# A change to a kernel

A Trainium2 kernel in raw Bass. Each change is traced through the code before it is run; then its result is given, and at the end why.

## The inputs

The reference program's inputs, by name, type and shape:

~~~text
x: float32 [2, 512, 1024]
ctx_4096: float32 [2, 1024, 1024]
fside_BxSxS_0: float32 [2, 512, 512]
L1_xattn_W1: float32 [6, 6]
L1_xattn_g1: float32 [6]
L1_xattn_b1: float32 [6]
L1_xattn_W2: float32 [3, 6]
L1_xattn_g2: float32 [3]
L1_xattn_b2: float32 [3]
L1_xattn_W3: float32 [1, 3]
L1_xattn_g3: float32 [1]
L1_xattn_b3: float32 [1]
~~~

## The kernel

This version passes the check below. Parts that the changes do not touch are left out, as marked.

~~~python
from contextlib import ExitStack
import numpy as np
import concourse.bass as bass
from concourse import mybir
F32 = mybir.dt.float32
F32R = mybir.dt.float32r
BF16 = mybir.dt.bfloat16
U32 = mybir.dt.uint32
ALU = mybir.AluOpType
ACT = mybir.ActivationFunctionType
AX_X = mybir.AxisListType.X
P = 128
HALF = 512
K0 = 8
K1 = 30
KP = 32
BLOCKS = 4
# ... lines 18 to 23 left out
def build(nc, x, ctx, fside, W1, g1, b1, W2, g2, b2, W3, g3, b3, out):
    B, N, C = x.shape
    D = ctx.shape[1]
    CT = C // P
    KT = D // P
    NT = N // P
    TILES = B * NT
    NH = N // HALF
    AB = N // P
    CH = 4
    CHUNKS = TILES // CH
    ITS = B * BLOCKS
# ... lines 36 to 38 left out
    U = TILES * K1
    CUTS = (HALF, HALF, HALF, 704)
    PIECES = [((t * P, CUTS[t], 0), (CUTS[t], N, 1)) if t < 4 else ((min(t, 6) * P, N, 1),) for t in range(NT)]
    TURN_IN = {2: {(0, KT - 1): 1}, NT: {}}
    def pieces_done(T):
        return (T // NT) * sum(len(q) for q in PIECES) + sum(len(q) for q in PIECES[:T % NT + 1])
    MIRROR = [[r for r in (range(t + 1, 4), range(max(4, t + 1), NT)) if len(r)] for t in range(NT)]
    def mirrors_done(T):
        return (T // NT) * sum(len(q) for q in MIRROR) + sum(len(q) for q in MIRROR[:T % NT + 1])
    with ExitStack() as st:
        def sb(name, shape, dt):
            return st.enter_context(nc.sbuf_tensor(name, shape, dt))
        def sem(name):
            return st.enter_context(nc.semaphore(name))
        with nc.sbuf_tensor("p_first", [P, KT, N], F32) as p_first:
            pass
        pts_h = sb("pts_h", [P, KT, N], F32R)
        with nc.sbuf_tensor("p_second", [P, KT, N], F32) as p_second:
            pass
        pts_l = sb("pts_l", [P, KT, N], F32R)
        nbr0 = sb("nbr0", [P, NT, N], F32R)
        with nc.sbuf_tensor("scores0", [P, NT, N], F32) as scores0:
            pass
        nbr1 = sb("nbr1", [P, NT, N], F32R)
        nbr = [nbr0, nbr1]
        X = sb("X", [P, B, NT, C], F32)
        with nc.sbuf_tensor("w_raw", [P, 2, CT, C], F32) as w_raw:
            pass
        wT = sb("wT", [P, 2, CT, C], F32R)
        scratch = sb("scratch", [P, 6 * N], F32)
        ident = sb("ident", [P, P], F32)
        ident_b = sb("ident_b", [P, P], BF16)
        mean_mat = sb("mean_mat", [P, P], F32)
        iota_r = sb("iota_r", [P, KP], F32)
        part = sb("part", [P, 1], F32)
# ... lines 74 to 82 stand in the diff
        tab_p = sb("tab_p", [P, 3, B, 3, AB], BF16)
        a_row = sb("a_row", [P, P], BF16)
        prm = sb("prm", [P, 77], F32)
        w_eff = sb("w_eff", [P, 6, 3], F32)
        stat = sb("stat", [P, 64], F32)
        small = sb("small", [P, 64], F32)
        more = sb("more", [P, 4, N], F32)
        p_d = [nc.dram_tensor(f"p_rows{i}", [N, C], F32, kind="Internal").ap() for i in range(B)]
        a_rows = nc.dram_tensor("a_rows", [CHUNKS, P, P], BF16, kind="Internal").ap()
        bank = [st.enter_context(nc.psum_tensor(f"bank{i}", [P, HALF], F32)) for i in range(6)]
        two = st.enter_context(nc.psum_tensor("bank67", [P, 2, HALF], F32))
        bank += [two[:, 0], two[:, 1]]
        x_flat = X[:].rearrange("p b t c -> p (b t c)")
        stage = [x_flat[:, 0:N], more[:, 2, :], more[:, 3, :]]             + [x_flat[:, k * N:(k + 1) * N] for k in range(1, KT - 2)]
        sq_half = [x_flat[:, (NS + b) * N:(NS + b + 1) * N] for b in range(B)]
        SC = 4
        score = [scores0[:, t, :] for t in range(NT)] + [scratch[:, s * N:(s + 1) * N] for s in range(SC)] \
            + [more[:, s, :] for s in range(4)]
        score0 = more[:, 0, :]
        score1 = [scratch[:, 0:SC * N].rearrange("p (s n) -> p s n", s=SC), more]
        adj = scratch[:, SC * N:(SC + 1) * N].bitcast(BF16).rearrange("p (s n) -> p s n", s=2)
        acc = [scratch[:, (SC + 1) * N:(SC + 2) * N], sq_half[1]]
# ... lines 105 to 111 stand in the diff
        r_all = scratch[:, 1500:1756].bitcast(BF16).rearrange("p (t k) -> p t k", t=TILES)
# ... lines 113 to 125 stand in the diff
        GP = 2 * GN
        oa = [scratch[:, 512 + 1024 * i:1536 + 1024 * i].bitcast(BF16).rearrange("p (n a) -> p n a", n=GP)
              for i in range(2)]
        mv = [scratch[:, 2560 + 1024 * i:3584 + 1024 * i].bitcast(BF16)
              .rearrange("p (n i r) -> p n i r", n=GP, i=4) for i in range(2)]
        eq = [scratch[:, 5280 + 256 * i:5536 + 256 * i].bitcast(BF16).rearrange("p (n r) -> p n r", n=GP)
              for i in range(2)]
        iota_a = scratch[:, 4992:5056].bitcast(BF16)
        iota_k = scratch[:, 5056:5072].bitcast(BF16)
        att_flat = [nbr[i][:].rearrange("p m n -> p (m n)") for i in range(2)]
        att_T = [a.rearrange("p (h r t n) -> p h r t n", h=2, r=AB, t=CH) for a in att_flat]
        xT = [(p_h, p_l), (q_h, q_l)]
        AHEAD = 6
        def parts(n):
            m = n % NT
            if n < AHEAD:
# ... lines 142 to 148 stand in the diff
            return len(SUMS.get(it, ()))
        def tiles_gathered(it):
            return sum(gathered(i) for i in range(it))
# ... lines 152 to 163 stand in the diff
        def pair(a):
            return slots(a, 2).rearrange("p (h n) -> p h n", h=2)
        def bn_col(a, n):
            return bank[7][:, U + a:U + a + n]
        s_w = [sem(f"w{i}_loaded") for i in range(2)]
        s_stage = [sem(f"stage_loaded{i}") for i in range(KT)]
# ... lines 170 to 205 left out
        s_sum = [sem(f"rows_landed{i}") for i in range(4)]
        s_own = [sem(f"own_rows_copied{i}") for i in range(4)]
        s_join = sem("sums_joined")
# ... lines 209 to 217 left out
        s_bc = [sem(f"a_broadcast{i}") for i in range(NB)]
# ... lines 219 to 221 left out
        s_look = sem("lookup_done")
# ... lines 223 to 233 left out
        s_h12 = sem("att_high_rounded")
        s_attq = sem("att_parts_ready")
# ... lines 236 to 246 left out
        MLP = {e: n + 1 for n, e in enumerate(
# ... lines 248 to 252 left out
        for T in range(1, NT - 1):
            late, early = (range(6, STEPS), range(5)) if T % 2 == 0 else (range(5, STEPS), range(6))
            FIRST_STEPS += [q for a, b in zip(late, early) for q in ((T, a), (T + 1, b))]
        STEP_LIST = FIRST_STEPS[82:] + [q for n in range(6) for q in ((NT - 1, 5 + n), (NT + n % 2, n // 2))] \
            + [(T, n) for Q in range(NT + 2, TILES, 2) for n in range(3) for T in (Q, Q + 1)] \
            + [(T, n) for Q in range(NT, TILES, 2) for n in range(3, STEPS) for T in (Q, Q + 1)]
        FIRST_STEPS = FIRST_STEPS[:82]
# ... lines 260 to 266 stand in the diff
        W_AT = NT * 4
        ROWS_AT = {30: 0, 33: 1, 36: 2, 44: 3}
        TURN_AT = {g + (2 if c < CHUNKS - 1 else 1): c for g, c in ROWS_AT.items()}
        G0 = max(SEL_AT) + 1
        M0 = G0 + TILES + 2
# ... lines 272 to 275 left out
        def gathered_at(it, m):
            return m + 2 - (NT - gathered(it))
        def turned_bank(it, e):
            return bank[(2 * CT * it + 2 * CT - 3 + e) % 3]
        MIXED = (2, 3, 4, 5, 6, 7, 9, 10, 11, 13)
        FIRST_NEEDS = (1, 1, 2, 3, 4, 5, 8, 8, 9, 12)
        NET_AT = {M0 + i: items for i, items in enumerate(NET)}
        T0 = M0 + len(NET)
        S0 = T0 + 6
        S_END = 2 * (16 * ITS - S0)
        TAIL = 4
        block = st.enter_context(nc.Block())
        def tail_groups(i):
# ... lines 289 to 292 left out
            return range(NG * (c + 1) + TAIL * t, NG * (c + 1) + TAIL * (t + 1)) if c < CHUNKS - 1 else range(0)
        @block.sync
        def _(sp):
            def load_stage(b, k):
                if b:
                    if k < 2:
                        sp.wait_ge(s_sq, k + 1)
                        sp.wait_ge(s_pl0, k + 1)
                    else:
                        sp.wait_ge(s_add[k % 2], k // 2)
                sp.dma_start(stage[k], ctx[b, k * P:(k + 1) * P, :]).then_inc(s_stage[k], 16)
            for k in range(KT):
                load_stage(0, k)
            sp.dma_start(w_raw[:, 1], fside[0].rearrange("(t p) o -> p t o", p=P)).then_inc(s_w[0], 16)
# ... lines 307 to 309 left out
            for w in (W1, g1, b1, W2, g2, b2, W3, g3, b3):
                n = int(np.prod(w.shape))
                flat = w.rearrange("a b -> (a b)") if len(w.shape) == 2 else w
                sp.dma_start(prm[:, off:off + n], flat.unsqueeze(0).to_broadcast([P, n])).then_inc(s_prm, 16)
                off += n
            for b in range(B):
                for j in range(3):
                    sp.dma_start(tab[:, b, j, :], ctx[b, 2 - j, :].rearrange("(a r) -> a r", r=AB)) \
                        .then_inc(s_prm, 16)
                    sp.dma_start(own[:, j, b * NT:(b + 1) * NT],
                                 ctx[b, 2 - j, :].rearrange("(t p) -> p t", p=P),
                                 allow_slow_non_contiguous=True).then_inc(s_prm, 16)
            for i, (t0, t1) in enumerate(((0, 4), (4, 8))):
                sp.wait_ge(s_pl1, KT + 4 + 2 * i)
                sp.dma_start(X[:, 0, t0:t1], x[0].rearrange("(t p) c -> p t c", p=P)[:, t0:t1]).then_inc(s_x[i], 16)
            for i, (t0, t1) in enumerate(((0, 6), (6, 8))):
                sp.wait_ge(s_p1, AHEAD)
                sp.wait_ge(s_v, TILES - 2 if i else NT - 1)
                sp.dma_start(X[:, 1, t0:t1], x[1].rearrange("(t p) c -> p t c", p=P)[:, t0:t1]) \
                    .then_inc(s_x[2 + i], 16)
            sp.wait_ge(s_adjT, TILES)
            sp.wait_ge(s_sel, NT + 4)
            for c in range(CHUNKS):
                if c < CHUNKS - 1:
                    sp.wait_ge(s_ar, c + 1)
                    sp.dma_start(a_rows[c], a_row[:]).then_inc(s_arow, 16)
            def store_p(n):
                it, m = n // NT, n % NT
                sp.wait_ge(s_p32, n + 1)
                sp.dma_start(p_d[it % B][m * P:(m + 1) * P, :], p_second[:, m, 0:HALF]).then_inc(s_pd[m], 16)
                e = m - NT + gathered(it)
# ... lines 341 to 354 stand in the diff
                        sp.wait_ge(s_sel, TILES)
                    if u == 9:
                        sp.wait_ge(s_ar, CHUNKS)
                        sp.dma_start(a_rows[CHUNKS - 1], a_row[:]).then_inc(s_arow, 16)
                    if u == 2 * CH * (CHUNKS - 1):
                        sp.wait_ge(s_arow, 16 * CHUNKS)
                    if u >= NB:
                        sp.wait_ge(s_look, u - NB + 1)
                    k = (t // 2) * KP + (t % 2) * KH
# ... lines 364 to 370 stand in the diff
                for cols in (slice(0, C),) if T < TILES - 1 else (slice(0, C // 2), slice(C // 2, C)):
                    sp.wait_ge(s_fo, T + 1 + (cols.start > 0))
                    sp.dma_start(out[b, t * P:(t + 1) * P, cols], X[:, b, t, cols]).then_inc(s_out, 16)
            sp.wait_ge(s_out, 16 * (TILES + 1))
        @block.gpsimd
        def _(pool):
# ... lines 377 to 393 left out
            def low_part(k, hf):
                cols = slice(hf * HALF, (hf + 1) * HALF)
                pool.wait_ge(s_ph, KT + KT * hf + k + 1)
                pool.tensor_tensor(pts_l[:, k, cols], stage[k][:, cols], pts_h[:, k, cols].bitcast(F32),
                                   ALU.subtract).then_inc(s_pl1, 1)
            def add_norm(T):
# ... lines 400 to 407 left out
                pool.tensor_tensor(score[T], score[T], sq_half[T // NT], ALU.add).then_inc(s_v, 1)
            def add_square(n):
# ... lines 410 to 412 left out
                pool.tensor_tensor(acc[0], acc[0], stage[n], ALU.add).then_inc(s_add[0], 1)
            def diagonal(T):
                pool.wait_ge(s_adj, T + 1)
                diag = adj[:, T % 2, (T % NT) * P:(T % NT + 1) * P]
                pool.tensor_tensor(diag, diag, ident_b[:], ALU.add).then_inc(s_diag, 1)
            def w_low(n):
                t, hi = n % CT, n // CT
                pool.wait_ge(s_wh, n + 1)
                pool.tensor_tensor(wT[:, 1 - hi, t, :], w_raw[:, 1 - hi, t, :], wT[:, hi, t, :].bitcast(F32),
                                   ALU.subtract).then_inc(s_wl, 1)
            def gram_diagonal(T):
                cols = slice((T - NT) * P, (T - NT + 1) * P)
# ... lines 425 to 448 left out
            def p_join(n):
                pool.wait_ge(s_pr, 2 * (n + 1))
                a, b, p = parts(n)
                pool.tensor_tensor(p, a, b, ALU.subtract).then_inc(s_p32, 1)
            def p_low(n):
                it, m = n // NT, n % NT
                pool.wait_ge(s_p0, n + 1)
                if it >= G_FIRST:
                    pool.wait_ge(s_pd[m], 16 * (it - G_FIRST + 1))
                    e = m - NT + gathered(it)
                    if e >= 0:
                        i, count = own_landed(it, e)
                        pool.wait_ge(s_own[i], 16 * count)
                pool.tensor_tensor(p_l[:, m, :], parts(n)[2], p_h[:, m, :].bitcast(F32), ALU.subtract).then_inc(s_p1, 1)
# ... lines 463 to 492 left out
            def tables():
# ... lines 494 to 496 left out
                pool.tensor_tensor(tab_rest[:], tab[:], tab_p[:, 0], ALU.subtract).then_inc(s_tab, 1)
# ... lines 498 to 500 left out
                pool.tensor_tensor(tab_rest[:], tab_rest[:], tab_p[:, 1], ALU.subtract).then_inc(s_tab, 1)
                pool.wait_ge(s_tab, 4)
                pool.tensor_copy(tab_p[:, 2], tab_rest[:]).then_inc(s_tab, 1)
            def gather(it, e, n):
                T = it % B * NT + NT - gathered(it) + e
                i, count = landed(it, e, n)
                if n == 0:
                    pool.wait_ge(s_own[i], 16 * own_landed(it, e)[1])
# ... lines 509 to 519 stand in the diff
                    pool.wait_ge(s_pd[m], 16 * (it - G_FIRST + 1))
                for n in range(K0):
                    for e in range(gathered(it)):
# ... lines 523 to 533 stand in the diff
                for s_ in range(16):
                    g = 16 * it + s_
                    for T in ADJ_AT.get(g, ()):
                        diagonal(T)
                    if g == 3:
                        add_norm(14)
# ... lines 540 to 550 left out
                    if s_ >= NT and it + 1 < ITS:
                        n = 2 * CT * (it + 1) + s_ - NT
                        p_join(n)
                        behind = 2 if it + 1 >= G_FIRST else 1
# ... lines 555 to 560 left out
        def _(act):
            def w_high(n):
                t, hi = n % CT, n // CT
                act.wait_ge(s_w[hi], 16)
                act.copy(wT[:, hi, t, :], w_raw[:, 1 - hi, t, :]).then_inc(s_wh, 1)
            def high_part(k):
                act.wait_ge(s_stage[k], 16)
                act.copy(pts_h[:, k, :], stage[k]).then_inc(s_ph, 1)
            def high_half(k, hf):
                cols = slice(hf * HALF, (hf + 1) * HALF)
# ... lines 571 to 575 left out
                act.copy(pts_h[:, k, cols], stage[k][:, cols]).then_inc(s_ph, 1)
# ... lines 577 to 587 left out
            def gram_out(T):
# ... lines 589 to 592 left out
                for c0, c1, o in PIECES[T % NT]:
                    own0 = max(c0, T % NT * P)
                    act.copy(score[T][:, own0:c1], bank[2 * (T % 2) + o][:, own0 - c0:c1 - c0]).then_inc(s_gc, 1)
            def mirror_out(T):
# ... lines 597 to 600 left out
                for i, r in enumerate(MIRROR[t]):
# ... lines 602 to 606 left out
                    act.copy(tiles, group).then_inc(s_tc, 1)
# ... lines 608 to 679 left out
            def p_high(n):
# ... lines 681 to 683 left out
                act.copy(p_h[:, n % NT, :], parts(n)[2]).then_inc(s_p0, 1)
            def q_high(g):
# ... lines 686 to 690 left out
                act.copy(q_h[:, j, 0:w], bank[g % 3][:, 0:w]).then_inc(s_qh, 1)
            def gathered_q_high(it, e):
                act.wait_ge(s_gt, tiles_gathered(it) + e + 1)
                m = CT - gathered(it) + e
                act.copy(q_h[:, CT:2 * CT, m * P:(m + 1) * P],
                         turned_bank(it, e)[:].rearrange("p (t n) -> p t n", t=CT)).then_inc(s_gqh, 1)
            def a_row_out(c):
# ... lines 698 to 700 left out
                act.copy(a_row[:], bank[6][:, 384:HALF]).then_inc(s_ar, 1)
            def onehot_a(u):
                act.wait_ge(s_bc[u % NB], 16 * (u // NB + 1))
                act.activation(bc[u % NB], bc[u % NB], ACT.Square, bias=minus_part[:, 0:1]).then_inc(s_dist, 1)
                act.wait_ge(s_dist, u // 2 + 1)
                act.activation(bc[u % NB], bc[u % NB], ACT.Relu, bias=1.0, scale=-1.0).then_inc(s_ohs, 1)
# ... lines 707 to 723 left out
            def side(g):
# ... lines 725 to 728 left out
                for T in ADJ_AT.get(g - 2, ()):
# ... lines 730 to 732 left out
                if 0 <= g - G0 < TILES:
# ... lines 734 to 740 left out
                for m in NET_AT.get(g, ()):
# ... lines 742 to 770 left out
                    if m == 46:
                        bn_apply("bn3a", 0, 1)
                    if m == 47:
                        act.wait_ge(s_mlp, MLP["exp"])
                        act.activation(slots(1), slots(0), ACT.Exp).then_inc(s_act, 1)
# ... lines 776 to 783 stand in the diff
                    xT_high(g - 16 * ITS + AB)
            def columns():
                act.wait_ge(s_scT, 1)
                act.copy(aT, bank[6][:].unsqueeze(2).to_broadcast([P, HALF, 2])).then_inc(s_sct, 1)
# ... lines 788 to 798 stand in the diff
                if q == 0:
                    act.wait_ge(s_m, 2 * CT * (ITS - 1))
                elif q == NG:
                    act.wait_ge(s_m, 2 * CT * ITS)
                elif q % NG == 0:
                    act.wait_ge(s_f, CH * (c - 1))
                act.copy(att_flat[c % 2].rearrange("p (x n) -> p x n", n=P)[:, :, (q % NG) * GN:(q % NG + 1) * GN],
                         bank[6 + q % 2][:].rearrange("p (n x) -> p x n", n=GN)).then_inc(s_scc, 1)
            def xT_high(n):
                if n == 0:
                    act.wait_ge(s_m, 2 * CT * ITS)
                    act.wait_ge(s_xu, NT * (ITS - 1))
                if n == NT:
                    act.wait_ge(s_xu, NT * ITS)
                act.copy(xT[n // NT][0][:, n % NT, :], X[:, n // NT, n % NT, :]).then_inc(s_xTh, 1)
# ... lines 814 to 850 left out
            for it in range(ITS):
                for j in range(2 * CT):
                    if 16 * it + j > S0:
                        spread_out(2 * (16 * it + j - S0) - 2)
                    q_high(2 * CT * it + j)
                    side(16 * it + j)
# ... lines 857 to 862 stand in the diff
                        if m:
# ... lines 864 to 871 stand in the diff
            for i in range(CHUNKS * CT):
                if i < AB and len(tail_groups(i)) <= 2:
                    xT_high(AB + i)
                for n, q in enumerate(tail_groups(i)):
                    if n == 2 and i < AB:
# ... lines 877 to 879 left out
        def _(dve):
            chain = [0]
            def link(ins):
                chain[0] += 1
                ins.then_inc(s_link, 1)
                dve.wait_ge(s_link, chain[0])
            def pts_low(k):
                dve.wait_ge(s_ph, k + 1)
                dve.tensor_tensor(pts_l[:, k, :], stage[k], pts_h[:, k, :].bitcast(F32),
                                  ALU.subtract).then_inc(s_pl0, 1)
            top_step = [0]
            after = {}
            def first_scores(b):
                dve.wait_ge(s_gc, pieces_done(b * NT))
                for hf in range(NH):
                    cols = slice(hf * HALF, (hf + 1) * HALF)
                    out = score[NT][:, cols] if b else score0[:, cols]
# ... lines 897 to 900 left out
                    dve.scalar_tensor_tensor(out, bank[4 + hf][:], -0.5 * P, score[b * NT][:, cols], ALU.mult,
                                             ALU.add).then_inc(s_v0, 1)
# ... lines 903 to 934 left out
            for k in range(KT):
                pts_low(k)
                if k >= 3 and k % 2:
# ... lines 938 to 940 left out
                    dve.tensor_tensor(acc[1], acc[1], stage[k], ALU.add).then_inc(s_add[1], 1)
# ... lines 942 to 944 left out
            def q_low(g):
# ... lines 946 to 948 left out
                dve.tensor_tensor(q_l[:, j, 0:w], bank[g % 3][:, 0:w], q_h[:, j, 0:w].bitcast(F32),
                                  ALU.subtract).then_inc(s_ql, 1)
            def gathered_q_low(it, e):
                m = CT - gathered(it) + e
                dve.wait_ge(s_gqh, tiles_gathered(it) + e + 1)
                dve.tensor_tensor(q_l[:, CT:2 * CT, m * P:(m + 1) * P],
                                  turned_bank(it, e)[:].rearrange("p (t n) -> p t n", t=CT),
                                  q_h[:, CT:2 * CT, m * P:(m + 1) * P].bitcast(F32),
                                  ALU.subtract).then_inc(s_gql, 1)
            def x_update(g):
                dst = X[:, g // NT % B, g % NT, :]
                dve.wait_ge(s_wm, g + 1)
                dve.scalar_tensor_tensor(dst, bank[3 + g % 3][:], 1.0 / (K0 + 1.0), dst,
                                         ALU.mult, ALU.add).then_inc(s_xu, 1)
# ... lines 963 to 972 left out
            def onehot_a(u):
                dve.wait_ge(s_bc[u % NB], 16 * (u // NB + 1))
                dve.tensor_scalar(bc[u % NB], bc[u % NB], part[:, 0:1], None, ALU.is_equal) \
                    .then_inc(s_oh, 1)
            def pick_r(u):
# ... lines 978 to 981 left out
                dve.wait_ge(s_look, u + 1)
                dve.tensor_tensor(pick, bank[6 + u % 2][:, 0:3 * KH * AB]
                                  .rearrange("p (k j r) -> p k j r", k=KH, j=3),
                                  oh_r.unsqueeze(2).to_broadcast([P, KH, 3, AB]), ALU.mult).then_inc(s_pick, 1)
# ... lines 986 to 997 left out
            def mix(n, c, dst, src, w, first=True, last=True):
                acc = tmp[:, c % 2]
                for j, a in enumerate(src):
# ... lines 1001 to 1004 left out
                    elif last:
                        dve.scalar_tensor_tensor(slots(dst), slots(a), w(j), acc, ALU.mult,
                                                 ALU.add).then_inc(s_mix, 1)
# ... lines 1008 to 1010 left out
            def bn_partial(first, n, some, last):
# ... lines 1012 to 1022 left out
                dve.tensor_tensor(stat[:, n:2 * n], t, both[:, 1], ALU.add).then_inc(s_bnin, 1)
            def bn_variance(layer, n):
# ... lines 1025 to 1029 left out
                dve.tensor_scalar(stat[:, 34:34 + n], stat[:, 34:34 + n], EPS_BN, None,
                                  ALU.add).then_inc(s_mlp, 1)
            def bn_coefficients(n, gain, bias, ev):
# ... lines 1033 to 1042 left out
                dve.tensor_tensor(stat[:, 58:58 + n], prm[:, bias:bias + n], t,
                                  ALU.subtract).then_inc(s_mlp, 1)
# ... lines 1045 to 1055 left out
            def network(n):
# ... lines 1057 to 1115 left out
                if n == 14:
                    ts(tmp, Y, 0.0, ALU.is_ge, 2.0, ALU.mult)
                    dve.scalar_tensor_tensor(A, tmp, -1.0, A, ALU.add, ALU.mult).then_inc(s_mix, 1)
# ... lines 1119 to 1154 left out
                if n == 47:
                    leaky(0, 1, "bn3a")
                    link(dve.tensor_reduce(small[:, 0:TILES], grid(0), AX_X, ALU.max))
                    dve.tensor_tensor(grid(0), grid(0), small[:, 0:TILES].unsqueeze(2)
                                      .to_broadcast([P, TILES, K1]), ALU.subtract).then_inc(s_mlp, 1)
                if n == 48:
                    dve.wait_ge(s_act, DONE["exp"])
                    link(dve.tensor_reduce(small[:, 16:16 + TILES], grid(1), AX_X, ALU.add))
                    link(dve.reciprocal(small[:, 32:32 + TILES], small[:, 16:16 + TILES]))
                    link(dve.memset(att32[:, :, K1:KP], 0.0))
# ... lines 1165 to 1193 stand in the diff
                    return dve.tensor_tensor(
                        out.rearrange("p n (x y) -> p n x y", y=2),
                        col[:, n0:n0 + GP].unsqueeze(2).to_broadcast([P, GP, m // 2, 2]),
                        row.rearrange("p (x y) -> p x y", y=2).unsqueeze(1).to_broadcast([P, GP, m // 2, 2]),
                        ALU.is_equal)
                against(eq[h % 2], rT, iota_k, KP).then_inc(s_eq, 1)
                against(oa[h % 2], aT, iota_a, P).then_inc(s_oa, 1)
                dve.wait_ge(s_eq, h + 1)
                dve.tensor_tensor(mv[h % 2].rearrange("p n i (x y) -> p n i x y", y=2),
                                  eq[h % 2].rearrange("p n (x y) -> p n x y", y=2).unsqueeze(2)
                                  .to_broadcast([P, GP, 4, KP // 2, 2]),
                                  att_q[:, n0:n0 + GP].unsqueeze(3).to_broadcast([P, GP, 4, KP // 2, 2]),
                                  ALU.mult).then_inc(s_mv, 1)
            def xT_low(n):
                dve.wait_ge(s_xTh, n + 1)
                hi, lo = xT[n // NT]
                dve.tensor_tensor(lo[:, n % NT, :], X[:, n // NT, n % NT, :], hi[:, n % NT, :].bitcast(F32),
                                  ALU.subtract).then_inc(s_xTl, 1)
            def side(g):
                for T, n in SEL_AT.get(g, ()):
# ... lines 1214 to 1216 left out
                if 0 <= g - G0 < TILES:
                    onehot_a(2 * (g - G0))
                for u in (2 * (g - G0) - 4, 2 * (g - G0) - 3):
                    if 0 <= u < 2 * TILES:
                        pick_r(u)
                for m in NET_AT.get(g, ()):
                    network(m)
# ... lines 1224 to 1231 stand in the diff
                    xT_low(g - 16 * ITS + AB - 1)
            for it in range(ITS):
                for j in range(2 * CT):
                    side(16 * it + j)
                    q_low(2 * CT * it + j)
                for m in range(NT):
                    side(16 * it + NT + m)
                    if 0 <= gathered_at(it, m) < gathered(it):
                        gathered_q_low(it, gathered_at(it, m))
                    x_update(NT * it + m)
            def result(i):
                dst = X[:, i // NT, i % NT, :]
                dve.wait_ge(s_f, i + 1)
                if i < TILES - 1:
                    dve.tensor_tensor(dst, bank[i % 3][:], dst, ALU.add).then_inc(s_fo, 1)
                    return
                for hf in range(2):
                    cols = slice(hf * C // 2, (hf + 1) * C // 2)
                    dve.wait_ge(s_f, TILES + hf)
                    dve.tensor_tensor(dst[:, cols], bank[(0, 3)[hf]][:, cols], dst[:, cols], ALU.add).then_inc(s_fo, 1)
            xT_low(AB - 1)
            for i in range(CHUNKS * CT):
                for n, q in enumerate(tail_groups(i)):
# ... lines 1255 to 1264 left out
            result(CHUNKS * CT - 1)
        @block.tensor
        def _(pe):
            def norms(b):
# ... lines 1269 to 1271 left out
                sums = acc if b == 0 else [diag_g]
                for hf in range(NH):
                    if b:
                        pe.wait_ge(s_dg, NT // 2 * (hf + 1))
                        pe.wait_ge(s_tc, mirrors_done(TILES - 1))
                    for i, a in enumerate(sums):
                        mm = pe.matmul(bank[4 + hf][:], mean_mat[:], a[:, hf * HALF:(hf + 1) * HALF],
                                       start=(i == 0), stop=(i == len(sums) - 1))
# ... lines 1280 to 1296 left out
            def ready(k, c0):
                pe.wait_ge(s_pl1, (0 if c0 < HALF else KT) + k + 1)
            def product(T, k, c0, c1, o):
                t = T % NT
                rows, cols = slice(t * P, (t + 1) * P), slice(c0, c1)
# ... lines 1302 to 1387 left out
            def wp(g):
                it, m = g // NT, g % NT
                hf, cols = m // CT, slice(m % CT * P, (m % CT + 1) * P)
# ... lines 1391 to 1399 left out
                else:
                    pe.wait_ge(s_gc, pieces_done(TILES - 1))
                if m >= NT - gathered(it):
                    pe.wait_ge(s_gql, tiles_gathered(it) + m - NT + gathered(it) + 1)
# ... lines 1404 to 1410 left out
            def turn_gathered(it, e):
                of = SUMS[it][e]
                if len(of) > 1:
                    pe.wait_ge(s_join, joined(it, e))
                else:
                    i, count = landed(it, e, K0 - 1)
                    pe.wait_ge(s_sum[i], 16 * count)
# ... lines 1418 to 1422 left out
            def turn_a(c):
# ... lines 1424 to 1426 left out
                else:
                    pe.wait_ge(s_nbr, TILES)
                pe.transpose(bank[6][:, 384:HALF], a_f, ident[:]).then_inc(s_aT, 1)
            def lookup(u):
# ... lines 1431 to 1435 left out
                pe.wait_ge(s_ar, CHUNKS)
                b = u // (2 * NT)
                for k in range(KH):
                    for i in range(3):
                        mm = pe.matmul(bank[6 + u % 2][:, k * 3 * AB:(k + 1) * 3 * AB],
                                       bc[u % NB][:, k * P:(k + 1) * P],
                                       tab_p[:, i, b].rearrange("p j r -> p (j r)"),
                                       start=(i == 0), stop=(i == 2))
                mm.then_inc(s_look, 1)
            def bn_sum(layer, n):
                pe.wait_ge(s_bnin, layer)
                pe.matmul(bank[7][:, 480:480 + 2 * n], mean_mat[:], stat[:, 0:2 * n],
                          start=True, stop=True).then_inc(s_bnps, 1)
            def side(g):
                if g == 1:
                    adj_turn(NT - 1)
                for T in ADJ_AT.get(g - 1, ()):
# ... lines 1453 to 1455 left out
                for u in (2 * (g - G0) - 2, 2 * (g - G0) - 1):
                    if 0 <= u < 2 * TILES:
                        lookup(u)
                for m in NET_AT.get(g, ()):
# ... lines 1460 to 1471 left out
            def turn_att():
                pe.wait_ge(s_att, 1)
                for c in range(CHUNKS):
                    mm = pe.transpose(bank[6][:, c * P:(c + 1) * P], a_all[:, c * P:(c + 1) * P], ident[:])
                mm.then_inc(s_scT, 1)
                for c in range(CHUNKS):
                    mm = pe.transpose(bank[7][:, c * P:(c + 1) * P], r4_all[:, c * P:(c + 1) * P], ident[:])
                mm.then_inc(s_scT, 1)
            def turn_weights():
                pe.wait_ge(s_sct, 1)
                for c in range(CHUNKS):
                    mm = pe.transpose(bank[6][:, c * P:(c + 1) * P],
                                      att32[:, CH * c:CH * (c + 1), :].rearrange("p t k -> p (t k)"), ident[:])
                mm.then_inc(s_scT, 1)
            def spread(q):
# ... lines 1487 to 1493 stand in the diff
                    for i in range(2):
                        m = (q % 2) * GN + n
                        mm = pe.matmul(bank[6 + q % 2][:, n * 2 * KP:(n + 1) * 2 * KP], oa[q // 2 % 2][:, m],
                                       mv[q // 2 % 2][:, m, 2 * i:2 * i + 2].rearrange("p h r -> p (h r)"),
                                       start=(i == 0), stop=(i == 1))
                mm.then_inc(s_sc, 1)
            for it in range(ITS):
# ... lines 1501 to 1508 left out
                for m in range(NT):
                    if 16 * it + NT + m > S0:
                        spread(2 * (16 * it + NT + m - S0) - 2)
                    if 0 <= gathered_at(it, m) < gathered(it):
                        turn_gathered(it, gathered_at(it, m))
                    wp(NT * it + m)
                    side(16 * it + NT + m)
            def attend(i):
# ... lines 1517 to 1523 left out
                o = bank[i % 3][:]
                if i == TILES - 1:
# ... lines 1526 to 1537 left out
            def last_attend(b, c, t):
                for hf in range(2):
                    cols = slice(hf * C // 2, (hf + 1) * C // 2)
                    o = bank[(0, 3)[hf]][:, cols]
# ... lines 1542 to 1569 left out
~~~

## The check

Each version is built for the chip and then run in the instruction-level simulator with its race detector on. The run must end, and the outputs must be finite and agree with the reference within bounds. A version can fail by a data race, a semaphore race, a deadlock, NaN or inf, wrong values, a read of memory that it has not written, or a refusal by the build. The simulator fills memory that was never written with NaN and refuses most reads of bytes that still belong to an earlier tile.

## Change 1, to the kernel above

~~~diff
--- before.py
+++ after.py
@@ -74,9 +74,9 @@
         minus_part = sb("minus_part", [P, 1], F32)
         minus_one = sb("minus_one", [P, 1], F32)
         slot_t = sb("slot_t", [P, 1], F32)
-        att_h12 = sb("att_h12", [P, P], F32R)
         vals = sb("vals", [P, 2, KP], F32)
         idx = sb("idx", [P, TILES, KP], U32)
+        idx_last = sb("idx_last", [P, 2, K0], U32)
         own = sb("own", [P, 3, TILES], F32)
         tab = sb("tab", [P, B, 3, AB], F32)
         tab_rest = sb("tab_rest", [P, B, 3, AB], F32)
@@ -105,7 +105,7 @@
         diag_g = scratch[:, (SC + 1) * N:(SC + 2) * N]
         p_h, p_l = pts_h[:, :, 0:HALF], pts_l[:, :, 0:HALF]
         q_h, q_l = pts_h[:, :, HALF:N], pts_l[:, :, HALF:N]
-        NB = 6
+        NB = 7
         KH = K1 // 2
         near = scratch[:, 0:3 * U].rearrange("p (j t k) -> p j t k", j=3, t=TILES)
         oh_r = scratch[:, 1440:1500].bitcast(BF16).rearrange("p (k r) -> p k r", k=KH)
@@ -113,13 +113,14 @@
         i_u = scratch[:, 1756:1884].bitcast(U32)
         a_f = scratch[:, 1884:2012]
         pick = scratch[:, 2012:2372].rearrange("p (k j r) -> p k j r", k=KH, j=3)
-        bc = [scratch[:, 2372 + 960 * i:3332 + 960 * i].bitcast(BF16) for i in range(3)]             + [more[:, i, 0:960].bitcast(BF16) for i in range(3)]
+        bc = [scratch[:, 2372 + 960 * i:3332 + 960 * i].bitcast(BF16) for i in range(3)]             + [more[:, i, 0:960].bitcast(BF16) for i in range(4)]
         att32 = scratch[:, 2400:2912].rearrange("p (t k) -> p t k", t=TILES)
         a_all = scratch[:, 2912:3424]
         r4_all = scratch[:, 3424:3936]
         i_all = scratch[:, 3936:4448].bitcast(U32)
-        l_tmp = scratch[:, 4864:4992]
-        aT = more[:, 2, 0:HALF].bitcast(BF16).rearrange("p (n y) -> p n y", y=2)
+        att_hi = scratch[:, 2912:3424]
+        l_tmp = scratch[:, 3424:3936]
+        aT = idx[:].rearrange("p t k -> p (t k)").bitcast(BF16).rearrange("p (n y) -> p n y", y=2)
         rT = scratch[:, 0:512].bitcast(BF16).rearrange("p (n y) -> p n y", y=2)
         att_q = more[:, 0:2, :].rearrange("p s n -> p (s n)").bitcast(BF16) \
             .rearrange("p (n i y) -> p n i y", i=4, y=2)
@@ -142,7 +143,7 @@
                 a = x_flat[:, 4 * N + n * HALF:4 * N + (n + 1) * HALF]
                 return a, x_flat[:, 7 * N + n % 2 * HALF:7 * N + (n % 2 + 1) * HALF], a
             return p_first[:, m, 0:HALF], p_second[:, m, 0:HALF], p_second[:, m, 0:HALF]
-        SUMS = {3: ((0,), (1,)), 4: ((0, 1),), 5: ((0, 1),), 6: ((0, 1),), 7: ((0,), (1,))}
+        SUMS = {4: ((0, 1, 2),), 5: ((0, 1, 2),), 6: ((0, 1, 2),), 7: ((0, 1), (2, 3))}
         G_FIRST = min(SUMS)
         sums = [more[:, 3 - i // 2, i % 2 * HALF:(i % 2 + 1) * HALF] for i in range(4)]
         def gathered(it):
@@ -152,12 +153,13 @@
         def landed(it, e, n):
             of = SUMS[it][e]
             i = of[n % len(of)]
-            return i, sum(K0 // len(t) for q in SUMS if q < it for t in SUMS[q] if i in t) + n // len(of) + 1
+            return i, sum(len(range(t.index(i), K0, len(t))) for q in SUMS if q < it for t in SUMS[q] if i in t) \
+                + n // len(of) + 1
         def own_landed(it, e):
             i = SUMS[it][e][0]
             return i, sum(t[0] == i for q in SUMS if q <= it for t in SUMS[q])
         def joined(it, e):
-            return sum(len(t) > 1 for q in SUMS if q < it for t in SUMS[q]) + sum(len(t) > 1 for t in SUMS[it][:e + 1])
+            return sum(len(t) - 1 for q in SUMS if q < it for t in SUMS[q]) + sum(len(t) - 1 for t in SUMS[it][:e + 1])
         def slots(a, n=1):
             return scratch[:, a * U:(a + n) * U]
         tmp = two[:, :, 0:U]
@@ -260,7 +262,7 @@
         STEPS_AT = (2, 3, 2, 3, 2, 3, 2, 2, 2, 2, 1, 2, 2, 1, 2, 1)
         SEL_AT, done = {}, 0
         for g in range(16 * ITS):
-            n = STEPS_AT[g % 16] + (5 if g == 0 else 0)
+            n = STEPS_AT[g % 16] + {0: 4, 1: 1}.get(g, 0)
             if done < len(STEP_LIST):
                 SEL_AT[g], done = STEP_LIST[done:done + n], done + n
         ADJ_AT = {3: (8, 9), 6: (10, 11), 9: (12, 13), 14: (14, 15)}
@@ -341,14 +343,13 @@
                 if e >= 0:
                     if tiles_gathered(it):
                         sp.wait_ge(s_gt, tiles_gathered(it))
+                    else:
+                        sp.wait_ge(s_look, 2 * TILES)
                     i, count = own_landed(it, e)
                     sp.dma_start(sums[i], p_second[:, m, 0:HALF]).then_inc(s_own[i], 16)
-            STORE_AT = {3: range(3), 6: (3, 4), 8: (5,), 10: (6,), 12: (7,)}
             for c in range(CHUNKS):
                 for t in range(2 * CH):
                     u = 2 * CH * c + t
-                    for m in STORE_AT.get(u, ()):
-                        store_p(NT * G_FIRST + m)
                     if u == 0:
                         sp.wait_ge(s_arow, 16 * (CHUNKS - 1))
                     if u == 3:
@@ -364,7 +365,7 @@
                     sp.dma_start(bc[u % NB],
                                  a_rows[c, k:k + KH, :].rearrange("k n -> (k n)").unsqueeze(0)
                                  .to_broadcast([P, KH * P])).then_inc(s_bc[u % NB], 16)
-            for n in range(NT * (G_FIRST + 1), NT * ITS):
+            for n in range(NT * G_FIRST, NT * ITS):
                 store_p(n)
             for T in range(TILES):
                 b, t = T // NT, T % NT
@@ -509,11 +510,14 @@
                 elif n < len(SUMS[it][e]):
                     if joined(it, -1):
                         pool.wait_ge(s_join, joined(it, -1))
+                    else:
+                        pool.wait_ge(s_look, 2 * TILES)
                 else:
                     pool.wait_ge(s_sum[i], 16 * (count - 1))
                 first = i != SUMS[it][e][0] and n < len(SUMS[it][e])
                 pool.indirect_dma_start(out=sums[i], out_offset=None, in_=p_d[it % B],
-                                        in_offset=bass.IndirectOffsetOnAxis(ap=idx[:, T, n:n + 1], axis=0),
+                                        in_offset=bass.IndirectOffsetOnAxis(
+                                            ap=idx_last[:, e, n:n + 1] if it == ITS - 1 else idx[:, T, n:n + 1], axis=0),
                                         compute_op=ALU.bypass if first else ALU.add).then_inc(s_sum[i], 16)
             def gathers(it):
                 for m in range(NT):
@@ -523,11 +527,14 @@
                         gather(it, e, n)
                 for e in range(gathered(it)):
                     of = SUMS[it][e]
-                    if len(of) > 1:
+                    for done, k in enumerate(reversed(range(1, len(of)))):
                         for n in range(K0 - len(of), K0):
-                            i, count = landed(it, e, n)
-                            pool.wait_ge(s_sum[i], 16 * count)
-                        pool.tensor_tensor(sums[of[0]], sums[of[0]], sums[of[1]], ALU.add).then_inc(s_join, 1)
+                            if n % len(of) in (0, k):
+                                i, count = landed(it, e, n)
+                                pool.wait_ge(s_sum[i], 16 * count)
+                        if done:
+                            pool.wait_ge(s_join, joined(it, e - 1) + done)
+                        pool.tensor_tensor(sums[of[0]], sums[of[0]], sums[of[k]], ALU.add).then_inc(s_join, 1)
             for it in range(ITS):
                 if it in SUMS:
                     gathers(it)
@@ -776,8 +783,7 @@
                 if g == T0 + 1:
                     columns()
                 if g == T0 + 2:
-                    for c in range(CHUNKS):
-                        round_high(c)
+                    round_high()
                 if g > S0:
                     spread_out(2 * (g - S0) - 1)
                 if g >= 16 * ITS - AB:
@@ -788,11 +794,9 @@
                 act.wait_ge(s_scT, 2)
                 act.activation(rT, bank[7][:].unsqueeze(2).to_broadcast([P, HALF, 2]), ACT.Identity,
                                bias=slot_t[:, 0:1]).then_inc(s_sct, 1)
-            def round_high(c):
+            def round_high():
                 act.wait_ge(s_scT, 3)
-                if c:
-                    act.wait_ge(s_attq, c)
-                act.copy(att_h12[:], bank[6][:, c * P:(c + 1) * P]).then_inc(s_h12, 1)
+                act.copy(att_hi.bitcast(F32R), bank[6][:]).then_inc(s_h12, 1)
             def spread_out(q):
                 c = q // NG
                 act.wait_ge(s_sc, q + 1)
@@ -857,6 +861,8 @@
                 for m in range(NT):
                     if 16 * it + NT + m > S0:
                         spread_out(2 * (16 * it + NT + m - S0) - 2)
+                    if 0 <= gathered_at(it, m) < gathered(it):
+                        gathered_q_high(it, gathered_at(it, m))
                     if it + 1 < ITS:
                         n = NT * (it + 1) + m
                         p_halves(n)
@@ -864,8 +870,6 @@
                             p_high(n - 1)
                         if m == NT - 1:
                             p_high(n)
-                    if 0 <= gathered_at(it, m) < gathered(it):
-                        gathered_q_high(it, gathered_at(it, m))
                     side(16 * it + NT + m)
             spread_out(S_END - 2)
             spread_out(S_END - 1)
@@ -1165,29 +1169,27 @@
                     tt(att32[:, :, 0:K1], grid(1), small[:, 32:32 + TILES].unsqueeze(2)
                        .to_broadcast([P, TILES, K1]), ALU.mult)
             def index_columns():
+                link(dve.tensor_scalar(idx_last[:], idx[:, TILES - 2:TILES, 0:K0], 0, None, ALU.logical_shift_right))
                 src = idx[:].rearrange("p t k -> p (t k)")
                 link(dve.tensor_scalar(i_all, src, P - 1, None, ALU.bitwise_and))
                 link(dve.tensor_copy(a_all, i_all))
                 link(dve.tensor_scalar(i_all, src, 7, None, ALU.logical_shift_right))
                 dve.tensor_scalar(r4_all, i_all, float(CH), None, ALU.mult).then_inc(s_att, 1)
-            def att_parts(c):
-                cols = slice(c * P, (c + 1) * P)
-                dve.wait_ge(s_h12, c + 1)
-                h = att_h12[:].bitcast(F32)
+            def att_parts():
+                dve.wait_ge(s_h12, 1)
                 def twice(a):
-                    return a.unsqueeze(2).to_broadcast([P, P, 2])
-                link(dve.tensor_copy(att_q[:, cols, 0], twice(h)))
-                link(dve.tensor_tensor(att_q[:, cols, 2], twice(h), att_q[:, cols, 0], ALU.subtract))
-                link(dve.tensor_tensor(l_tmp, bank[6][:, cols], h, ALU.subtract))
-                link(dve.tensor_copy(att_q[:, cols, 1], twice(l_tmp)))
-                dve.tensor_tensor(att_q[:, cols, 3], twice(l_tmp), att_q[:, cols, 1],
-                                  ALU.subtract).then_inc(s_attq, 1)
+                    return a.unsqueeze(2).to_broadcast([P, HALF, 2])
+                link(dve.tensor_copy(att_q[:, :, 0], twice(att_hi)))
+                link(dve.tensor_tensor(att_q[:, :, 2], twice(att_hi), att_q[:, :, 0], ALU.subtract))
+                link(dve.tensor_tensor(l_tmp, bank[6][:], att_hi, ALU.subtract))
+                link(dve.tensor_copy(att_q[:, :, 1], twice(l_tmp)))
+                dve.tensor_tensor(att_q[:, :, 3], twice(l_tmp), att_q[:, :, 1], ALU.subtract).then_inc(s_attq, 1)
             def onehots(h):
                 n0 = GP * h
                 if h == 0:
                     dve.wait_ge(s_sct, 2)
                     dve.wait_ge(s_iota, 2)
-                    dve.wait_ge(s_attq, CHUNKS)
+                    dve.wait_ge(s_attq, 1)
                 if h >= 2:
                     dve.wait_ge(s_sc, 2 * (h - 1))
                 def against(out, col, row, m):
@@ -1224,8 +1226,7 @@
                 if g == T0 - 1:
                     index_columns()
                 if g == T0 + 3:
-                    for c in range(CHUNKS):
-                        att_parts(c)
+                    att_parts()
                 if g >= S0:
                     onehots(g - S0)
                 if g > 16 * ITS - AB:
@@ -1487,7 +1488,7 @@
                 pe.wait_ge(s_oa, q // 2 + 1)
                 pe.wait_ge(s_mv, q // 2 + 1)
                 if q == 0:
-                    pe.wait_ge(s_attq, CHUNKS)
+                    pe.wait_ge(s_attq, 1)
                 if q >= 2:
                     pe.wait_ge(s_scc, q - 1)
                 for n in range(GN):
~~~

### Trace

1. Inventory of the hunks, in order.
 - `att_h12` (512 B) goes and `idx_last` [P,2,8] U32 (64 B) comes.
 - `NB` goes 6→7, with a fourth `more` slot in `bc` (`more[:,3]`).
 - `att_hi` = scratch 2912:3424, `l_tmp` = 3424:3936, and `aT` moves from `more[:,2]` onto `idx`.
 - `SUMS` starts at 4, with triples; `landed` and `joined` are recounted.
 - `SEL_AT` shifts one step from g=0 to g=1.
 - SP: a wait on `s_look`, `STORE_AT` dropped, all `store_p` after the broadcasts.
 - Pool: a `s_look` wait, `idx_last` for it=7, a multi-way join.
 - ACT: one `round_high`; `gathered_q_high` ahead of `p_halves`.
 - DVE: `idx_last` copy, one `att_parts`, `s_attq` 1. PE: `s_attq` 1.

2. Space and shapes. SBUF shrinks by 448 B per partition. `idx` is 16·32 = 512 words, so 1024 bf16, which is [512,2] for `aT`. `att_q` is 2048 words, so 4096 bf16 = 512·4·2, and whole-width writes of [P,512,2] fit. The shift by 0 on U32 has the form of the neighbouring shift by 7; the Trainium skill says shifts are exact in raw-bit mode. One more semaphore is added through `s_bc`.

3. `NB` = 7. `u`=6 now writes `more[:,3]` without a look wait. Is an old score there still read? `s_sel >= TILES` is printed inside an earlier `u` branch, apparently `u == 3`, so it precedes `bc[3..6]`. `u`=7 waits `s_look` 1 before reusing `bc[0]`; `u`=31 waits 25 and reuses `bc[3]`, whose last user was `u`=24. Counts 16·(u//7+1) agree on every reader.

4. `G0`. The step list is 12+18+64 = 94 (82 run earlier, with `STEPS` = 11 inferred). Iterations 0 and 1 take 37+32 = 69, and the remaining 25 end at g=43, so `G0`=44 both before and after. At the start only 7/3 becomes 6/4 steps; (7,8) moves to DVE `side(1)`. PE's `adj_turn(NT-1)` at g=1 waits for nothing from DVE `side(1)`. `M0`=62; the last lookup is at g=60.

5. Stores for it=4. SP reaches `store_p(32)` after the broadcast of `u`=31, needing `s_look` 25, which is PE g=57. Pool's `p_low(32)` near that time waits `s_pd`. Can the lookup need Pool's p_l of it 4? It is used from g=64; lookups end at g=60. The own row m=7 waits `s_look` 32. No cycle appears.

6. Sums against `bc`. Own rows go to `sums[0]` in `more[:,3]`, behind `s_look` 32. For n=1,2 in it=4, `joined(4,-1)`=0, so Pool waits `s_look` 32. For n=3, i=0 and count=2, so it waits 16·1. Slot totals for K0=8 are 3,3,2, as `len(range(t.index(i), K0, 3))` gives.

7. Joins. it=4: k=2 waits n=5 and n=6; then k=1 waits n=6, n=7 and `s_join` ≥ 1. `joined(4,0)`=2 is what `turn_gathered` takes. it=7: `joined(7,-1)`=6, then 7 and 8. Own counts in it=7 are `s_own[0]` 4 and `s_own[2]` 1. SP's reuse waits `s_gt` 3, which follows PE's read of the joined sum. Additions into one sum are serialised by full counts, as the Trainium skill requires of accumulating DMAs.

8. `p_d` reuse. `store_p(48)` overwrites `p_d[0]`; SP has waited `s_gt` 1 in `store_p(47)`, so `gathers(4)` are complete. For it=7, `store_p(55)` waited `s_gt` 2. Closed.

9. Attention parts. `round_high` writes over `a_all` after `s_scT` 3, which follows PE's transposes of `a_all` and `r4_all`. `l_tmp` over `r4_all` follows `s_h12`. The `mv` buffers overlap both, but `onehots(0)` is later on DVE and waits `s_attq` 1 after linked predecessors. PE's `spread(0)` waits `s_attq` 1, so DVE's bank 6 read is over. The single increment suits every printed wait.

10. ACT order. `gathered_q_high(6,0)` at m=5 waits `s_gt` from PE's turn at g=109, which needs Pool's join at the start of it=6. Pool's joins do not need the later `p_halves`. No deadlock.

11. `aT` over `idx`. The last readers are `index_columns` and the gathers up to it=6. ACT writes at `T0`+1 after `s_scT` 1, which covers DVE. Is the gather of it=6 finished? ACT learns that at g=109 through `s_gt` 3, so the write is ordered if `T0`+1 ≥ 109. `T0` = 62+len(`NET`), and `NET` is left out; items number up to 48, so 108 to 111 is plausible.

12. `idx_last`. DVE writes it at `T0`-1; Pool's indirect DMAs read it from g=112. The printed waits are `s_own`, `s_join`, `s_sum`, `s_pd`; none names the copy. Is it ordered indirectly? `s_own` of it=7 follows `s_gt` 3, hence PE past `side(108)`; with `T0`=107 or less, `turn_att` has already waited `s_att`. With `T0`=109, ACT's `columns` at g=110 precedes `p_halves(63)`, which `p_join(63)` awaits. With `T0`=110 or more the printed chain is thin, and the edge would have to come from left-out lines, such as Pool's hooks or `p_halves`. The instruction stands first in `index_columns` and is linked, so any wait reaching `s_att` covers it.

13. Weighing. The counting, aliasing and join changes close. The riskiest new access is Pool's read of `idx_last`, paired with `aT` over `idx`. Both close when `s_att` reaches Pool through `turn_att`/`columns` and `s_gt` 3 reaches ACT, which depends on the hidden length of `NET`. If either fails, the first fault would be a data race. No printed line establishes one, so a pass is the likelier forecast, with modest confidence.

Verdict before the run: it passes the check (chance of passing: 60 in 100).

### Result

The version passed the check. It also gave the right result on a Trainium2 chip.

## Why change 1 passed

A near version deadlocked:

~~~text
DeadlockException: Deadlock detected!
simulate(): machine quiescent with 10 timeline(s) still parked — deadlock:
  Core 0: PL waits for an instruction of its own.
  Core 0: PL is stuck at I-694 (TensorTensor, kernel.py:537): sums_joined (Sem165) is 0 and must be >= 1. PL I-694 (TensorTensor, kernel.py:537) would add 1, but PL is stuck at it; 7 more instructions would add to it.
  Core 0: DVE is stuck at I-2992 (TensorTensor, kernel.py:958): gathered_q_high_ready (Sem167) is 0 and must be >= 1. ACT I-1666 (TensorCopy, kernel.py:702) would add 1, but comes 11 instructions after I-1648, where ACT is stuck; 4 more instructions would add to it.
[cut]
~~~

From that version to this one:

~~~diff
--- before.py
+++ after.py
@@ -528,11 +528,11 @@
                 for e in range(gathered(it)):
                     of = SUMS[it][e]
-                    for k in sorted(range(1, len(of)), key=lambda k: K0 - k > K0 // len(of) * len(of)):
+                    for done, k in enumerate(reversed(range(1, len(of)))):
                         for n in range(K0 - len(of), K0):
                             if n % len(of) in (0, k):
                                 i, count = landed(it, e, n)
                                 pool.wait_ge(s_sum[i], 16 * count)
-                        if k > 1:
-                            pool.wait_ge(s_join, joined(it, e - 1) + k - 1)
+                        if done:
+                            pool.wait_ge(s_join, joined(it, e - 1) + done)
                         pool.tensor_tensor(sums[of[0]], sums[of[0]], sums[of[k]], ALU.add).then_inc(s_join, 1)
             for it in range(ITS):
~~~

The easiest place to break is Pool's in-place join of three partial sums. In iteration 4, `SUMS` gives `(0, 1, 2)` and K0 is 8. The loop runs k=2 first, waiting for the gathers n=5 and n=6, then k=1, waiting for n=6 and n=7. Both adds write `sums[0]`, so the second must wait for the first. `if done:` with `joined(it, e - 1) + done` does this: no `s_join` wait before k=2, then 0+1 before k=1. PE's `joined(4, 0)` is 2, the count after both.

The near version also ran k=2 first. Its sort key is False for k=2 (6 > 6) and True for k=1 (7 > 6). But it took the wait from k's value: `if k > 1` made that first join wait for 0+2-1 = 1. Only a join increments `s_join`, so Pool waited at I-694 for its own increment. The message says so: `sums_joined` is 0, must be >= 1, and I-694 would add it. The "7 more instructions" fit eight joins in all: two in each of iterations 4, 5 and 6, and one for each of iteration 7's two tiles. DVE's wait on `gathered_q_high_ready` is likely downstream, since the turn that ACT needs awaits that join. The rule that a wait must not need its own or a later increment on its queue follows from the code and the message.

The trace in hindsight. The forecast was right. Step 7 decided it: "k=2 waits n=5 and n=6; then k=1 waits n=6, n=7 and `s_join` ≥ 1", with targets 2 after iteration 4 and 6, 7, 8 around iteration 7, all recounted. It did not single this out as the riskiest place. Step 4 inferred `STEPS` = 11 from left-out lines, though its 94 steps and `G0` = 44 recount.

Steps 11 and 12 left open the order of `aT` over `idx` and of Pool's read of `idx_last`, because `NET`'s length is hidden; "108 to 111" was a guess. The clean simulator run reported no race on either in the built program. Which edge orders them is not printed, and the correct chip result does not prove that order by itself.

To carry over. When a pairwise join on one queue becomes a multi-way join whose order is computed, list the joins in executed order and check that each wait target counts only the joins already issued, the first one included, and that the reader's target equals the total.
